# A change to a kernel

A Trainium2 kernel in raw Bass for eight cores. Each change is traced through the code before it is run; then its result is given, and at the end why.

## The inputs

From the reference program:

~~~python
kernel_name = 'mk_sandwich_d1_jaxref_1024_862c37'
def setup_inputs(seed: int = 0):
    np.random.seed(seed)
    _w = jnp.asarray
    def _L0_attn_setup():
        import jax, jax.numpy as jnp
        import numpy as np
        B, T = (4, 4096)
        D_MODEL, N_HEADS = (1024, 16)
        N_SINKS, WINDOW = (4, 512)
        D_HEAD = D_MODEL // N_HEADS
        key = jax.random.key(seed)
        k1, k2, k3, k4, k5 = jax.random.split(key, 5)
        s = D_MODEL ** (-0.5)
        x = jax.random.normal(k1, (B, T, D_MODEL), dtype=jnp.float32)
        Wq = jax.random.normal(k2, (D_MODEL, D_MODEL), dtype=jnp.float32) * s
        Wk = jax.random.normal(k3, (D_MODEL, D_MODEL), dtype=jnp.float32) * s
        Wv = jax.random.normal(k4, (D_MODEL, D_MODEL), dtype=jnp.float32) * s
        Wo = jax.random.normal(k5, (D_MODEL, D_MODEL), dtype=jnp.float32) * s
        return {'x': x, 'Wq': Wq, 'Wk': Wk, 'Wv': Wv, 'Wo': Wo}
    _L0_attn_in = _L0_attn_setup()
    def _L0_ffn_setup():
        import jax, jax.numpy as jnp
        import numpy as np
        def _bitlinear(x, w_latent):
            scale = jax.lax.stop_gradient(jnp.clip(jnp.mean(jnp.abs(w_latent), axis=1, keepdims=True), 1e-05, None))
            tern = jnp.clip(jnp.round(w_latent / scale), -1.0, 1.0)
            w = w_latent + jax.lax.stop_gradient(tern - w_latent)
            return x @ (w * scale).T
        key = jax.random.key(seed)
        ks = jax.random.split(key, 6)
        dim, hidden, rank = (1024, 4096, 16)
        B, S = (4, 4096)
        x = jax.random.normal(ks[0], (B, S, dim), dtype=jnp.float32)
        w_fc = 0.02 * jax.random.normal(ks[1], (hidden, dim), dtype=jnp.float32)
        w_proj = 0.02 * jax.random.normal(ks[2], (dim, hidden), dtype=jnp.float32)
        u = 0.02 * jax.random.normal(ks[3], (hidden, rank), dtype=jnp.float32)
        v = 0.02 * jax.random.normal(ks[4], (rank, dim), dtype=jnp.float32)
        fast_b = jax.random.normal(ks[5], (rank, rank), dtype=jnp.float32)
        gate = jnp.float32(0.05)
        return {'x': x, 'fast_b': fast_b, 'w_fc': w_fc, 'w_proj': w_proj, 'u': u, 'v': v, 'gate': gate}
    _L0_ffn_in = _L0_ffn_setup()
    _d = {
        "L0_attn_x": _L0_attn_in["x"],
        "L0_attn_Wq": _L0_attn_in["Wq"],
        "L0_attn_Wk": _L0_attn_in["Wk"],
        "L0_attn_Wv": _L0_attn_in["Wv"],
        "L0_attn_Wo": _L0_attn_in["Wo"],
        "L0_ffn_fast_b": _L0_ffn_in["fast_b"],
        "L0_ffn_w_fc": _L0_ffn_in["w_fc"],
        "L0_ffn_w_proj": _L0_ffn_in["w_proj"],
        "L0_ffn_u": _L0_ffn_in["u"],
        "L0_ffn_v": _L0_ffn_in["v"],
        "L0_ffn_gate": _L0_ffn_in["gate"],
    }
    _x0 = _d["L0_attn_x"]
    _d["L0_attn_x"] = jax.random.normal(jax.random.fold_in(jax.random.key(seed), 1), (2, 16384, 1024), dtype=_x0.dtype)
    del _x0
    return _d
~~~

## The kernel

This version passes the check below. Parts that the changes do not touch are left out, as marked.

~~~python
import numpy as np
from contextlib import ExitStack
import concourse.bass as bass
import concourse.mybir as mybir
from concourse.bass_utils import run_bass_kernel_spmd
F32 = mybir.dt.float32
BF16 = mybir.dt.bfloat16
FP8 = mybir.dt.float8e4
AF = mybir.ActivationFunctionType
ALU = mybir.AluOpType
AX = mybir.AxisListType
B, T, D = 2, 16384, 1024
HF, R = 4096, 16
NH, DH, SINKS, WIN, CTX = 16, 64, 4, 512, 516
# ... lines 15 to 19 left out
TOK = NIN + NACT
EPS = 1e-5
NEG = -1.0e9
TT = 512
NTILE = TOK // TT
NSUB = TT // 128
NI = TOK // 128
ROWB = TOK - 256
DCN = D // 128
HCN = HF // 128
OCN = D // 128
NFU = HF // 128
NPU = OCN * 4
# ... lines 33 to 53 stand in the diff
    t_x = DI("x", [TOK, D])
    t_ctx = DI("ctx", [CN, D])
# ... lines 56 to 71 left out
    with ExitStack() as octx:
        sbuf = lambda n, s, dt: octx.enter_context(nc.sbuf_tensor(n, s, dt))
        s_fc = sbuf("Sfc", [128, DCN * HF], BF16)
        s_pj = sbuf("Spj", [128, HCN * D], FP8)
        hsc2 = sbuf("hsc2", [128, NFU], F32)
        oscb = sbuf("oscb", [128, D], F32)
        cvec = sbuf("cvecs", [128, 8], F32)
        identb = sbuf("identb", [128, 128], BF16)
        identf = sbuf("identf", [128, 128], F32)
        r2 = sbuf("r2", [128, HCN * TT], BF16)
        xnT = sbuf("xnT", [128, DCN * TT], BF16)
        xs = [sbuf(f"xs{i}", [128, D], F32) for i in range(2)]
        xn = [sbuf(f"xn{i}", [128, D], BF16) for i in range(2)]
        rpp = [sbuf(f"rpp{i}", [128, TT], F32) for i in range(2)]
# ... lines 86 to 93 left out
        wsum = sbuf("wsum", [128, NUNIT], F32)
        thr = sbuf("thr", [128, NFU + OCN], F32)
# ... lines 96 to 114 stand in the diff
            wsl = [asb(f"wsl{i}", [128, DCN * 256], BF16) for i in range(2)]
            QA = asb("QA", [128, 256], BF16)
# ... lines 117 to 136 left out
            with ExitStack() as kctx:
                ksb = lambda n, s, dt: kctx.enter_context(
                    nc.sbuf_tensor(n, s, dt))
# ... lines 140 to 145 left out
        fcb = [octx.enter_context(nc.psum_tensor(f"fcb{i}", [128, 512], F32))
               for i in range(3)]
        pjp = octx.enter_context(nc.psum_tensor("pjp", [128, 1024], F32))
        xp = octx.enter_context(nc.psum_tensor("xp", [128, 1024], F32))
# ... lines 150 to 157 stand in the diff
        us3 = v3(us, R)
        xnT3 = v3(xnT, TT)
        eps_p = cvec[:, 3:4]
# ... lines 161 to 166 stand in the diff
        OT3 = OT[:, 0:DCN * NACT].rearrange("p (c t) -> p c t", t=NACT)
# ... lines 168 to 182 stand in the diff
        d_tr = [sem(f"d_tr{i}") for i in range(3)]
        d_xs = [sem("d_xs0"), sem("d_xs1")]
        d_xt = [sem("d_xt0"), sem("d_xt1")]
        d_xr = [sem("d_xr0"), sem("d_xr1")]
# ... lines 187 to 197 left out
        a_abs = sem("a_abs")
# ... lines 199 to 201 left out
        a_ut = sem("a_ut")
# ... lines 203 to 211 stand in the diff
        v_lst = sem("v_lst")
# ... lines 213 to 223 left out
        v_mx = sem("v_mx")
# ... lines 225 to 235 left out
        p_fc = sem("p_fc")
        a_rl = sem("a_rl")
        v_r2 = sem("v_r2")
        a_r2 = sem("a_r2")
        p_pj = sem("p_pj")
        v_x1 = sem("v_x1")
        a_x1 = sem("a_x1")
        v_xn = sem("v_xn")
        p_xt = sem("p_xt")
        a_xt = sem("a_xt")
        v_y = sem("v_y")
# ... lines 247 to 251 left out
        a_own = sem("a_own")
# ... lines 253 to 273 stand in the diff
                if i == NI - 1:
                    sync.dma_start(dst[:], t_xa[0:128, :]).then_inc(landed,
                                                                    16)
                    return
# ... lines 278 to 297 stand in the diff
                sync.wait_ge(v_out, i + 1)
                sync.dma_start(t_out[i * 128:(i + 1) * 128, :], yy[i % 2][:]
                               ).then_inc(d_out[i % 2], 16)
                if i + 2 < NI:
# ... lines 302 to 309 stand in the diff
                    else:
                        sync.wait_ge(v_pad, 1)
                    sync.dma_start_transpose(
                        PT[:].rearrange("p (c t) -> p c t", t=128), Pb[:]
                    ).then_inc(d_pt, 16)
# ... lines 315 to 319 left out
            sync.dma_start(x0[0], t_x[256:384, :]).then_inc(d_x0[0], 16)
            wload(3)
            sync.dma_start(us[:], t_u[:, :]).then_inc(d_us, 16)
            sync.dma_start(x0[1], t_x[384:512, :]).then_inc(d_x0[1], 16)
            for n in range(4, 7):
                wload(n)
            sync.dma_start(identf[:], t_id[:, :]).then_inc(d_idf, 16)
# ... lines 327 to 354 stand in the diff
                        after_norm2(i + s)
# ... lines 356 to 359 left out
        def _(gp):
            def rows(g):
                if g > 0:
                    gp.wait_ge(v_lnr, g)
# ... lines 364 to 366 left out
            def weights(m, src):
# ... lines 368 to 374 stand in the diff
            rows(1)
# ... lines 376 to 380 left out
            for q in range(4):
                gp.wait_ge(p_k, 2 * q + 2)
                weights(3 * q + 2, piece(t_wv, q))
                gp.wait_ge(p_q, q + 1)
                weights(3 * q + 3, piece(t_wk, q + 1) if q < 3 else
                        piece(t_wo, 0))
                gp.wait_ge(p_v, 2 * q + 2)
# ... lines 388 to 397 left out
            gp.dma_start(t_xa[0:128, :], yA).then_inc(d_xaw, 16)
            gp.wait_ge(v_att, 2)
            gp.dma_start(t_xa[128:129, :], yB[:]).then_inc(d_xaw, 16)
        @block.tensor
        def _(te):
            def turn(i):
                te.wait_ge(v_xn, i + 1)
                if i > 0:
                    te.wait_ge(a_xt, i)
                if i == 2:
                    te.wait_ge(a_ut, 1)
                for dc in range(DCN):
                    tr = te.transpose(pt[:, dc * 128:dc * 128 + 128],
# ... lines 411 to 429 stand in the diff
                mm.then_inc(p_fc, 1)
            def proj_part(i, half, lo, hi, dst):
                j, s = divmod(i, NSUB)
                for hc in range(lo, hi):
                    if s == 0 and half == 0 and j == 0:
                        te.wait_ge(a_r2, hc + 1)
                    elif s == 0 and half == 0:
# ... lines 437 to 445 stand in the diff
                n = 2 * i + half
# ... lines 447 to 452 stand in the diff
                proj_part(i, half, 0, HCN, pjb[half]).then_inc(p_pj, 1)
            def ut(g):
                te.wait_ge(v_us, g + 1)
                te.wait_ge(a_xt, NSUB if g > 0 else 2)
# ... lines 457 to 463 left out
            def low_rank(n):
# ... lines 465 to 467 left out
                for half in range(2):
                    if n > 0:
                        te.wait_ge(v_lr, 2 * (n - 1) + half + 1)
# ... lines 471 to 485 stand in the diff
                    te.wait_ge(a_rl, HCN)
                if q == 4:
                    te.wait_ge(a_osc, 1)
                te.wait_ge(v_thr, NFU // GRP + q + 1)
# ... lines 490 to 547 left out
            def values(q, k):
                w = wt(3 * q + 2)
                te.wait_ge(a_e, 4 * q + 1)
                for kk in range(2):
                    lo = (2 * k + kk) * 128
                    for dc in range(DCN):
                        mm = te.matmul(
                            xh[1 - k][:, kk * 256:kk * 256 + 256],
                            ctxT3[:, dc, lo:lo + 128],
                            w[:, dc * 256:dc * 256 + 256],
                            start=(dc == 0), stop=(dc == DCN - 1))
                if k == 1:
                    te.wait_ge(a_v, 2 * q + 1)
                    for dc in range(DCN):
                        mm = te.matmul(
                            xh[1][0:SINKS, 0:256], ctxT3[:, dc, CS:CN],
                            w[:, dc * 256:dc * 256 + 256],
                            start=(dc == 0), stop=(dc == DCN - 1))
                mm.then_inc(p_v, 1)
            def scores(h):
# ... lines 568 to 570 left out
                if k > 0:
# ... lines 572 to 578 stand in the diff
                                        (k // 2) * WIN + WIN],
# ... lines 580 to 583 left out
            def weighted(h):
# ... lines 585 to 590 stand in the diff
                    te.matmul(xh[1][r, 128:256],
# ... lines 592 to 597 left out
            def row_scores():
                te.wait_ge(a_e, NH)
                for c in range(DCN):
                    mm = te.matmul(xh[0][0:NH, 0:SINKS],
# ... lines 602 to 617 left out
            def outputs(p):
# ... lines 619 to 628 left out
                for c in range(DCN):
                    mm = te.matmul(xh[1][0:1, cols], OT3[:, c, 128:129],
                                   w[:, c * 256:c * 256 + 256],
                                   start=(c == 0), stop=(c == DCN - 1))
                mm.then_inc(p_wo, 1)
            def attend(t):
                if 1 <= t <= NG:
                    ln_turn(t - 1)
                elif T_QUAD <= t < T_LAST:
                    q, s = divmod(t - T_QUAD, QSTEPS)
                    if s < 2:
# ... lines 640 to 647 stand in the diff
                        weighted(4 * q + STEP_O[s])
# ... lines 649 to 659 left out
            for half in range(2):
                mm = te.matmul(pjb[half][0:16, :], fbTg[:],
                               vsb[:, half * 512:half * 512 + 512],
                               start=True, stop=True)
            mm.then_inc(p_g, 1)
# ... lines 665 to 670 left out
            turn(3)
# ... lines 672 to 681 stand in the diff
                    ut(n // GRP + 1)
                if n + 3 < NFU:
                    low_rank(n + 3)
                if n > NFU and n % GRP == 3:
                    out_scale((n - NFU) // 4)
# ... lines 687 to 703 stand in the diff
                            attend(fc_step(j, hc))
# ... lines 705 to 713 stand in the diff
            def settled(inst):
# ... lines 715 to 721 left out
            def rstd1(i):
                sc.wait_ge(v_x1, i + 1)
                rstd(rs1[:, i:i + 1], lv1[:, i:i + 1],
                     mv1[:, 2 * i + 1:2 * i + 2]).then_inc(a_x1, 1)
            def rstd2(i):
                sc.wait_ge(v_y2, i + 1)
                rstd(rs2[:, i:i + 1], lv2[:, i:i + 1],
                     mv2[:, 2 * i + 1:2 * i + 2]).then_inc(a_y2, 1)
            def turned(i):
                s = i % NSUB
                sc.wait_ge(p_xt, i + 1)
                sc.activation(xnT3[:, :, s * 128:s * 128 + 128],
                              pt[:].rearrange("p (c t) -> p c t", t=128),
                              AF.Copy).then_inc(a_xt, 1)
            def relu(j, hc):
                n = HCN * j + hc
                if 1 < n < HCN + 2:
                    sc.wait_ge(a_r2, n - 1)
# ... lines 740 to 746 stand in the diff
                sc.wait_ge(a_rl, hc + 1)
# ... lines 748 to 766 stand in the diff
            def ut_copy(g):
                if g > 1:
                    sc.wait_ge(p_lr, 2 * GRP * (g - 1))
                sc.wait_ge(p_ut, g + 1)
                sc.activation(uTs[0:16, (g % 2) * 512:(g % 2) * 512 + 512],
                              pt[0:16, 0:512], AF.Copy).then_inc(a_ut, 1)
# ... lines 773 to 805 left out
            def values(q, k):
                sc.wait_ge(p_v, 2 * q + k + 1)
                cp = sc.activation(Vt[:, k * 512:k * 512 + 512], xh[1 - k],
                                   AF.Copy)
                if k == 1:
                    cp = sc.activation(VS[:, q * 256:q * 256 + 256],
                                       xh[1][0:SINKS, 0:256], AF.Copy)
                cp.then_inc(a_v, 1)
# ... lines 814 to 842 left out
            def outputs(p):
                if p % 2 == 1:
                    cols = slice((p // 2) * 512, (p // 2) * 512 + 512)
                    sc.wait_ge(p_wo, p + 1)
                    sc.activation(yA[:, cols], xh[0], AF.Copy)
# ... lines 848 to 853 stand in the diff
                    if t > 0:
                        ln_turned(t - 1)
                elif t < T_LAST:
                    q, s = divmod(t - T_QUAD, QSTEPS)
                    if s < 2:
# ... lines 859 to 866 stand in the diff
                        weighted(4 * q + STEP_O[s])
# ... lines 868 to 905 left out
            abssum(5)
# ... lines 907 to 916 stand in the diff
                    out_scale(0)
                if 3 <= n < HCN + 3:
                    relu(0, n - 3)
                    square(n - 3)
# ... lines 921 to 930 stand in the diff
                            rstd2(i - 1)
                        if hc % 4 == 3:
                            attend(fc_step(j, hc))
                for s in range(NSUB):
                    if more and s < 3:
# ... lines 936 to 946 stand in the diff
            own = [0]
            def settled(inst):
                own[0] += 1
# ... lines 950 to 961 stand in the diff
                ve.bn_stats(st6[:, 0:6], rows1(i)[:, 0:512])
                settled(ve.bn_stats(st6[:, 6:12], rows1(i)[:, 512:1024]))
                ve.bn_aggr(mv1[:, 2 * i:2 * i + 2], st6[:]).then_inc(v_x1, 1)
            def apply1(i):
# ... lines 966 to 974 stand in the diff
                stats1(i)
                apply1(i)
            def scaled(i, half):
                n = 2 * i + half
                cols = slice(512 * half, 512 * half + 512)
                if half == 0 and i > 1:
                    ve.wait_ge(d_out[i % 2], 16 * (i // 2))
                if i < NSUB and half == 0:
                    src = held[i]
                    ve.wait_ge(p_early, i + 1)
                else:
                    src = pjb[i % 2] if i < NSUB else pjb[half]
                    ve.wait_ge(p_pj, n + 1)
                ve.tensor_tensor(yy[i % 2][:, cols], src, oscb[:, cols],
                                 ALU.mult).then_inc(v_y, 1)
                ve.wait_ge(v_y, n + 1)
                if half == 0 and i > 0:
                    ve.wait_ge(v_y2, i)
                ve.bn_stats(s2[:, 6 * half:6 * half + 6],
                            yy[i % 2][:, cols]).then_inc(v_st, 1)
            def stats2(i):
                ve.wait_ge(v_st, 2 * i + 2)
                ve.bn_aggr(mv2[:, 2 * i:2 * i + 2], s2[:]).then_inc(v_y2, 1)
            def norm2(i):
                ve.wait_ge(a_y2, i + 1)
                settled(ve.tensor_scalar(yy[i % 2][:], yy[i % 2][:],
                                         mv2[:, 2 * i:2 * i + 1],
                                         rs2[:, i:i + 1],
                                         ALU.subtract, ALU.mult))
            def plus_x(i):
                ve.wait_ge(d_xr[i % 2], 16 * (i // 2 + 1)
                           + (16 if i == NI - 2 else 0))
                ve.tensor_tensor(yy[i % 2][:], yy[i % 2][:], xr[i % 2][:],
                                 ALU.add).then_inc(v_out, 1)
# ... lines 1009 to 1017 stand in the diff
                if g < NFU // GRP:
# ... lines 1019 to 1022 left out
                    ve.tensor_tensor(hsc2[:, c], thr[:, c], thr[:, c],
                                     ALU.mult).then_inc(v_thr, 1)
# ... lines 1025 to 1027 left out
                    ve.tensor_tensor(
# ... lines 1029 to 1032 left out
                        ALU.mult).then_inc(v_us, 1)
                else:
# ... lines 1035 to 1040 left out
                    ve.tensor_scalar(nthr[:, q:q + 1], thr[:, q:q + 1], -1.0,
                                     None, ALU.mult).then_inc(v_thr, 1)
                ve.wait_ge(v_thr, g + 1)
            def cut(n):
                g = n // GRP
# ... lines 1046 to 1054 stand in the diff
                if n < NFU:
                    for half in range(2):
# ... lines 1057 to 1075 stand in the diff
                settled(ve.bn_stats(ast6[0:n, 6:12], src[:, 512:1024]))
                ve.bn_aggr(amv[0:n, 2 * g:2 * g + 2],
# ... lines 1078 to 1108 left out
            def row_scores():
# ... lines 1110 to 1115 left out
                ve.tensor_scalar(nmx[0:NH, 1:2], nmx[0:NH, 0:1], 0.125, None,
                                 ALU.mult).then_inc(v_mx, 1)
                ve.wait_ge(a_e, NH + 1)
                settled(ve.reciprocal(nmx[0:NH, 3:4], nmx[0:NH, 2:3]))
                ve.tensor_scalar(pB[:], sB[:, 4:8], nmx[0:NH, 3:4], None,
                                 ALU.mult).then_inc(v_pn, 1)
            def residual(k, y, x):
# ... lines 1123 to 1126 left out
                settled(ve.tensor_scalar(y, y, amv[0:n, 2 * g:2 * g + 1],
                                         ars[0:n, g:g + 1], ALU.subtract,
                                         ALU.mult))
# ... lines 1130 to 1136 stand in the diff
                    if s in STEP_S:
                        scores(4 * q + STEP_S[s])
                elif t == T_LAST:
                    row_scores()
                elif t == T_NORM:
                    residual(0, yA, xA)
                elif t == T_NORM + 1:
                    residual(1, yB[:], xB)
# ... lines 1145 to 1154 left out
            cut(1)
# ... lines 1156 to 1169 stand in the diff
                            scaled(i - 1, 1)
# ... lines 1171 to 1178 left out
                for s in range(NSUB):
                    if j == 0 and s == 0:
                        ve.wait_ge(a_osc, 2)
                        scaled(0, 0)
                    if more and s < 3:
                        norm1(i + 4 + s)
                        if s == 2:
# ... lines 1186 to 1197 stand in the diff
            scaled(NI - 1, 1)
# ... lines 1199 to 1202 left out
def _stage_inputs(L0_attn_x, Wq, Wk, Wv, Wo, fast_b, w_fc, w_proj, u, v, gate):
# ... lines 1204 to 1209 left out
    shared = {
        "wq": _stw(Wq),
        "wk": _stw(Wk),
# ... lines 1213 to 1219 stand in the diff
        "fbT": np.ascontiguousarray(np.asarray(fast_b, np.float32).T),
        "gate": np.full((R, 1), np.asarray(gate, np.float32), np.float32),
        "cvec": np.tile(np.array([[1.0, 0.5, -0.5, EPS, 2.0, -1.0, 0, 0]],
# ... lines 1223 to 1264 left out
~~~

## The check

Each version is built for the chip and then run in the instruction-level simulator with its race detector on. The run must end, and the outputs must be finite and agree with the reference within bounds. A version can fail by a data race, a semaphore race, a deadlock, NaN or inf, wrong values, a read of memory that it has not written, or a refusal by the build. The simulator fills memory that was never written with NaN and refuses most reads of bytes that still belong to an earlier tile.

## Change 1, to the kernel above

~~~diff
--- before.py
+++ after.py
@@ -33,21 +33,36 @@
 NUNIT = NFU + NPU
 GRP = 4
 NSLOT = 9
-AHEAD = 8
+NRING9 = 49
+SLOT = [n % NSLOT if n < NRING9 else (7, 8, 0, 1, 2, 3)[(n - NRING9) % 6]
+        for n in range(NUNIT)]
+TURN_OF = [SLOT[:n].count(SLOT[n]) for n in range(NUNIT)]
+USERS = [[n for n in range(NUNIT) if SLOT[n] == k] for k in range(NSLOT)]
+AFTER = {n: m for u in USERS for n, m in zip(u, u[1:])}
+XROWS = {11: 0, 13: 1, 15: 2, 17: 3}
+XTURN = 36
+SUMS = [[u for u in range(8, NUNIT)
+         if u - (8 if u < NRING9 else 5) == n] for n in range(NUNIT)]
+CHUNKS = [[] for n in range(NUNIT)]
+for c in range(24):
+    CHUNKS[36 + 3 * c // 4 if c < 16 else 48 + 3 * (c - 16) // 2].append(c)
+LATE = range(24, HCN)
+STATS = {25: 4, 26: 5, 27: 6, 28: 7}
 NG = 6
 GROWS = [128, 128, 128, 128, 128, 5]
 CA, CB, CS, CN = 512, 640, 641, 645
 T_QUAD = NG + 1
-QSTEPS = 17
+QSTEPS = 13
 T_LAST = T_QUAD + 4 * QSTEPS
 T_WO = T_LAST + 3
 T_NORM = T_WO + 4
-STEP_S = {3: 0, 8: 1, 11: 2, 14: 3}
-STEP_O = {7: 0, 10: 1, 13: 2, 16: 3}
+STEP_S = {3: 0, 6: 1, 8: 2, 10: 3}
+STEP_D = {4: 0, 7: 1, 9: 2, 11: 3}
+STEP_O = {7: 0, 9: 1, 11: 2, 12: 3}
 def fc_step(j, hc):
-    return 4 + 16 * (j - 1) + hc // 4
+    return 16 * (j - 2) + hc // 4 - 1
 def proj_step(j, s, half):
-    return s if j == 0 else 4 + 16 * (j - 1) + 8 + 2 * s + half
+    return 16 * (j - 2) + 7 + 2 * s + half
 def build_nc():
     nc = bass.Bass("TRN2", target_bir_lowering=False)
     DI = lambda n, s: nc.dram_tensor(n, s, F32, kind="ExternalInput")
@@ -96,19 +111,23 @@
         nthr = sbuf("nthr", [128, NFU + OCN], F32)
         rthr = sbuf("rthr", [128, NFU], F32)
         xy = [sbuf(f"xy{i}", [128, D], F32) for i in range(4)]
+        with ExitStack() as rctx:
+            r2b = rctx.enter_context(
+                nc.sbuf_tensor("r2b", [128, HCN * TT], BF16))
         with ExitStack() as pctx:
             psb = lambda n, s, dt: pctx.enter_context(nc.sbuf_tensor(n, s, dt))
-            stg = xy + [psb(f"stg{i}", [128, D], F32) for i in range(3)] + xs
-            below = [psb(f"below{i}", [128, D], BF16) for i in range(2)]
-            tern = [psb(f"tern{i}", [128, D], BF16) for i in range(3)]
-            absd = psb("absd", [128, D], BF16)
+            us = psb("us", [128, NFU * R], F32)
+            uTs = psb("uTs", [16, 2 * GRP * 128], BF16)
+            gfold = psb("gfold", [16, D], BF16)
             usd = psb("usd", [128, 2 * GRP * R], BF16)
-            uTs = psb("uTs", [16, 2 * GRP * 128], BF16)
-            us = psb("us", [128, NFU * R], F32)
-            gfold = psb("gfold", [16, D], BF16)
             fbTf = psb("fbTf", [16, R], F32)
             fbTg = psb("fbTg", [16, R], F32)
             gatef = psb("gatef", [16, 1], F32)
+            tern = [psb(f"tern{i}", [128, D], BF16) for i in range(3)]
+            stg = xy + [psb(f"stg{i}", [128, D], F32) for i in range(3)] + xs
+            below = [psb(f"below{i}", [128, D], BF16) for i in range(2)]
+            absd = psb("absd", [128, D], FP8)
+            tern8 = [psb(f"ternp{i}", [128, D], FP8) for i in range(3)]
         with ExitStack() as actx:
             asb = lambda n, s, dt: actx.enter_context(nc.sbuf_tensor(n, s, dt))
             ctxT = asb("ctxT", [128, DCN * CN + 2], BF16)
@@ -150,8 +169,8 @@
         pt = octx.enter_context(nc.psum_tensor("pt", [128, 1024], BF16))
         pjb = [pjp[:, 0:512], pjp[:, 512:1024]]
         xh = [xp[:, 0:512], xp[:, 512:1024]]
+        late = [pjb[0], pjb[1], pt[:].bitcast(F32)]
         held = [xh[0], xh[1], fcb[0][:], fcb[1][:]]
-        tbank = [b.bitcast(BF16) for b in pjb]
         xb = [b.bitcast(BF16) for b in xh]
         v3 = lambda t, w: t[:].rearrange("p (c t) -> p c t", t=w)
         sfc3 = v3(s_fc, HF)
@@ -161,6 +180,10 @@
         vsb = r2[0:16, 4 * D:6 * D].bitcast(F32)
         x0 = [r2[:, 2 * D * k:2 * D * k + 2 * D].bitcast(F32)
               for k in range(2)]
+        xe = [s_pj[:, 4 * D * k:4 * D * k + 4 * D].bitcast(F32)
+              for k in range(NSUB)]
+        xne = [oscb[:, k * D // 2:(k + 1) * D // 2].bitcast(BF16)
+               for k in range(2)]
         xr = xy[0:2]
         yy = xy[2:4]
         ctxT3 = ctxT[:, 0:DCN * CN].rearrange("p (c t) -> p c t", t=CN)
@@ -168,15 +191,18 @@
         yA = ctxT[:, 0:2 * D].bitcast(F32)
         xA = ctxT[:, 2 * D:4 * D].bitcast(F32)
         xB = wsl[0][0:1, :].bitcast(F32)
-        def spj_cols(n):
-            q, k = divmod(n - NFU, 4)
-            return s_pj[:].rearrange("p (c o) -> p c o", o=D)[
-                :, 8 * k:8 * k + 8, q * 128:q * 128 + 128]
+        spj_pair = s_pj[:].bitcast(BF16).rearrange("p (c o) -> p c o", o=D)
+        spj_even = s_pj[:].rearrange("p (c o e) -> p c e o", o=D, e=2)
+        def squares(j):
+            return r2b if j == 1 else r2
+        def xn_of(i):
+            return xne[i - 6] if i in (6, 7) else xn[i % 2][:]
         sem = lambda n: octx.enter_context(nc.semaphore(n))
         d_cst = sem("d_cst")
         d_cv = sem("d_cv")
         d_w = sem("d_w")
         d_us = sem("d_us")
+        d_xe = [sem(f"d_xe{i}") for i in range(NSUB)]
         d_idf = sem("d_idf")
         d_x0 = [sem("d_x00"), sem("d_x01")]
         d_stg = [sem(f"d_stg{i}") for i in range(NSLOT)]
@@ -203,9 +229,7 @@
         v_ab = sem("v_ab")
         p_lr = sem("p_lr")
         v_lr = sem("v_lr")
-        p_un = sem("p_un")
         p_early = sem("p_early")
-        a_ev = sem("a_ev")
         p_osc = sem("p_osc")
         a_osc = sem("a_osc")
         v_zero = sem("v_zero")
@@ -253,21 +277,25 @@
         block = octx.enter_context(nc.Block())
         @block.sync
         def _(sync):
+            def turned(m):
+                if m < NFU:
+                    sync.dma_start_transpose(
+                        sfc3[:, :, m * 128:m * 128 + 128], tern[m % 3][:]
+                    ).then_inc(d_tr[m % 3], 16)
+                else:
+                    q, k = divmod(m - NFU, 4)
+                    sync.dma_start_transpose(
+                        spj_pair[:, 4 * k:4 * k + 4, q * 128:q * 128 + 128],
+                        tern8[m % 3][:].bitcast(BF16)
+                    ).then_inc(d_tr[m % 3], 16)
             def wload(n):
-                m = n - NSLOT
-                if m >= 0:
-                    sync.wait_ge(v_ab, m + 1)
-                    if m < NFU:
-                        sync.dma_start_transpose(
-                            sfc3[:, :, m * 128:m * 128 + 128], tern[m % 3][:]
-                        ).then_inc(d_tr[m % 3], 16)
                 if n < NFU:
                     src = t_wfc[n * 128:(n + 1) * 128, :]
                 else:
                     q, k = divmod(n - NFU, 4)
                     src = t_wpj[q * 128:(q + 1) * 128, k * D:(k + 1) * D]
-                sync.dma_start(stg[n % NSLOT][:], src).then_inc(
-                    d_stg[n % NSLOT], 16)
+                sync.dma_start(stg[SLOT[n]][:], src).then_inc(
+                    d_stg[SLOT[n]], 16)
             def load(dst, i, landed):
                 if i >= NI - 2:
                     sync.wait_ge(d_xaw, 32)
@@ -278,20 +306,22 @@
                 sync.dma_start(dst[:], t_x[i * 128:(i + 1) * 128, :]
                                ).then_inc(landed, 16)
                 if i == NI - 2:
-                    sync.wait_ge(landed, 16 * (i // 2 + (landed is not
-                                                         d_xs[0])))
+                    sync.wait_ge(landed, 16 * (i // 2 - 2 if landed is d_xs[0]
+                                               else i // 2 + 1))
                     sync.dma_start(dst[0:1, :], t_xa[128:129, :]
                                    ).then_inc(landed, 16)
+            def turn(i):
+                s = i % NSUB
+                sync.dma_start_transpose(
+                    xnT3[:, :, s * 128:s * 128 + 128], xn_of(i)
+                ).then_inc(d_xt[i % 2], 16)
             def after_norm1(i):
                 if i >= NI:
                     return
                 sync.wait_ge(v_xn, i + 1)
                 if i % NSUB == 0:
                     sync.wait_ge(p_fc, HCN * (i // NSUB))
-                s = i % NSUB
-                sync.dma_start_transpose(
-                    xnT3[:, :, s * 128:s * 128 + 128], xn[i % 2][:]
-                ).then_inc(d_xt[i % 2], 16)
+                turn(i)
                 if i + 2 < NI:
                     load(xs[i % 2], i + 2, d_xs[i % 2])
             def after_norm2(i):
@@ -302,8 +332,8 @@
                     load(xr[i % 2], i + 2, d_xr[i % 2])
             def attend(t):
                 q, s = divmod(t - T_QUAD, QSTEPS)
-                if 0 <= q < 4 and s in STEP_S:
-                    h = 4 * q + STEP_S[s]
+                if 0 <= q < 4 and s in STEP_D:
+                    h = 4 * q + STEP_D[s]
                     sync.wait_ge(v_pn, h + 1)
                     if h > 0:
                         sync.wait_ge(p_o, h)
@@ -327,28 +357,44 @@
             sync.wait_ge(v_xn, 1)
             wload(7)
             sync.wait_ge(v_xn, 2)
-            for n in range(8, NUNIT):
-                wload(n)
-            sync.wait_ge(v_ab, NUNIT - 2)
-            load(xs[0], 4, d_xs[0])
-            sync.wait_ge(v_ab, NUNIT - 1)
-            load(xs[1], 5, d_xs[1])
-            sync.wait_ge(v_ab, NUNIT)
-            load(xr[0], 0, d_xr[0])
-            load(xr[1], 1, d_xr[1])
+            wload(8)
+            for m in range(NUNIT):
+                sync.wait_ge(v_ab, m + 1)
+                turned(m)
+                if m in AFTER:
+                    wload(AFTER[m])
+                if m in XROWS:
+                    k = XROWS[m]
+                    sync.dma_start(xe[k], t_x[512 + 128 * k:640 + 128 * k, :]
+                                   ).then_inc(d_xe[k], 16)
+                if m == XTURN:
+                    sync.wait_ge(v_xn, 2 * NSUB)
+                    sync.wait_ge(p_fc, HCN)
+                    for k in range(NSUB):
+                        turn(NSUB + k)
+                if m == USERS[7][-1]:
+                    load(xs[0], 8, d_xs[0])
+                if m == USERS[8][-1]:
+                    load(xs[1], 9, d_xs[1])
+                if m == USERS[1][-1]:
+                    load(xr[1], 1, d_xr[1])
+                if m == USERS[0][-1]:
+                    load(xr[0], 0, d_xr[0])
             for j in range(NTILE):
                 i = NSUB * j
+                if j > 1:
+                    attend(fc_step(j, 3))
                 if j > 0:
-                    attend(fc_step(j, 3))
                     after_norm2(i - 1)
+                if j > 1:
                     for hc in range(7, HCN, 4):
                         attend(fc_step(j, hc))
                 for s in range(NSUB):
-                    if s < 3:
+                    if j > 0 and s < 3:
                         after_norm1(i + 4 + s)
                         if s == 2:
                             after_norm1(i + 7)
-                    if j > 0:
+                    if j > 1:
                         attend(proj_step(j, s, 0))
                         attend(proj_step(j, s, 1))
                     if s < 3:
@@ -368,7 +414,7 @@
                 gp.dma_start(wsl[m % 2][:], src).then_inc(d_wt[m % 2], 16)
             piece = lambda t, q: t[q * 128:(q + 1) * 128, :]
             gp.dma_start(identb[:], t_id[:, :]).then_inc(d_cst, 16)
-            gp.wait_ge(p_un, NPU)
+            gp.wait_ge(p_pj, 4 * NSUB)
             rows(0)
             gp.dma_start(mask[:], t_mw[:, :]).then_inc(d_msk, 16)
             gp.dma_start(msB[:], t_ms[:, :]).then_inc(d_msk, 16)
@@ -411,19 +457,23 @@
                                       xn[i % 2][:, dc * 128:dc * 128 + 128],
                                       identb[:])
                 tr.then_inc(p_xt, 1)
+            def rows_in(j):
+                te.wait_ge(d_xt[0], 32 * j)
+                te.wait_ge(d_xt[1], 32 * j)
             def fc(j, hc):
                 n = HCN * j + hc
-                if 2 < n < HCN + 3:
-                    te.wait_ge(a_rl, n - 2)
-                elif n > 2:
+                if j == 0:
+                    if n > 2:
+                        te.wait_ge(a_rl, n - 2)
+                    te.wait_ge(d_tr[hc % 3], 16 * (hc // 3 + 1))
+                elif n - 3 >= HCN:
                     te.wait_ge(v_r2, n - 2 - HCN)
-                if j == 0:
-                    te.wait_ge(d_tr[hc % 3], 16 * (hc // 3 + 1))
-                if j == 1 and hc < 3:
-                    te.wait_ge((a_osc, v_y, v_y)[hc], (2, 5, 7)[hc])
+                if j == 2 and hc < 3:
+                    te.wait_ge((v_y, a_osc, v_y)[hc], (7, 2, 5)[hc])
+                bank = late[hc % 3] if j == 1 else fcb[n % 3][:, 0:TT]
                 for dci in range(DCN):
                     mm = te.matmul(
-                        fcb[n % 3][:, 0:TT],
+                        bank,
                         s_fc[:, dci * HF + hc * 128:dci * HF + hc * 128 + 128],
                         xnT[:, dci * TT:(dci + 1) * TT],
                         start=(dci == 0), stop=(dci == DCN - 1))
@@ -437,9 +487,10 @@
                         te.wait_ge(v_r2, HCN * (j - 1) + hc + 1)
                     mm = te.matmul(
                         dst,
-                        r2[:, hc * TT + s * 128:hc * TT + s * 128 + 128],
-                        s_pj[:, hc * D + half * 512:
-                             hc * D + half * 512 + 512],
+                        squares(j)[:, hc * TT + s * 128:
+                                   hc * TT + s * 128 + 128],
+                        spj_even[:, hc // 2, hc % 2,
+                                 half * 512:half * 512 + 512],
                         start=(hc == 0), stop=(hc == HCN - 1))
                 return mm
             def proj(i, half):
@@ -447,6 +498,8 @@
                 if i < NSUB:
                     if i > 1:
                         te.wait_ge(v_y, n - 3)
+                    else:
+                        te.wait_ge(v_r2, HCN)
                     proj_part(i, 1, 0, HCN, pjb[i % 2]).then_inc(p_pj, 2)
                     return
                 te.wait_ge(v_y, n - 1)
@@ -471,15 +524,9 @@
                     te.matmul(xh[half], uTs[0:16, c:c + 128],
                               gfold[0:16, half * 512:half * 512 + 512],
                               start=True, stop=True).then_inc(p_lr, 1)
-            def unit(n):
-                if n > NFU + 1:
-                    te.wait_ge(a_ev, n - NFU - 1)
-                te.wait_ge(v_ab, n + 1)
-                for blk in range(DCN):
-                    cols = slice(blk * 128, blk * 128 + 128)
-                    mm = te.transpose(tbank[n % 2][:, cols],
-                                      tern[n % 3][:, cols], identb[:])
-                mm.then_inc(p_un, 1)
+            def weights_in(n):
+                for m in range(n - 3, n):
+                    te.wait_ge(d_tr[m % 3], 16 * (m // 3 + 1))
             def out_scale(q):
                 if q == 0:
                     te.wait_ge(d_idf, 16)
@@ -572,7 +619,7 @@
                     te.wait_ge(a_e, h)
                 if k == 1:
                     te.wait_ge(a_v, 2 * q + 2)
-                if k == 2:
+                if k == 3:
                     te.wait_ge(a_o, 2 * q + 1)
                 qa = QA[r, (k // 2) * 128:(k // 2) * 128 + 128]
                 te.matmul(xh[0], qa, KT[r, (k // 2) * WIN:
@@ -585,6 +632,8 @@
                 q, k = divmod(h, 4)
                 r = slice(64 * (h % 2), 64 * (h % 2) + 64)
                 te.wait_ge(d_pt, 16 * (h + 1))
+                if k < 3:
+                    te.wait_ge(v_mx, h + 2)
                 if k == 0:
                     te.wait_ge(a_v, 2 * q + 2)
                 for kc in range(4):
@@ -640,8 +689,8 @@
                         keys(q, s)
                     elif s == 2:
                         queries(q)
-                    elif s in (5, 6):
-                        values(q, s - 5)
+                    elif s in (4, 5):
+                        values(q, s - 4)
                     elif s in STEP_S:
                         scores(4 * q + STEP_S[s])
                     elif s in STEP_O:
@@ -672,10 +721,12 @@
             low_rank(1)
             te.wait_ge(a_xt, NSUB)
             for n in range(NUNIT):
-                if n >= NFU:
-                    unit(n)
                 if 2 <= n < HCN + 2:
                     fc(0, n - 2)
+                for hc in CHUNKS[n]:
+                    if hc == 0:
+                        rows_in(1)
+                    fc(1, hc)
                 if n == 0:
                     low_rank(2)
                 if n == 1 or (n > 1 and n % GRP == 0 and n + 4 < NFU):
@@ -687,17 +738,18 @@
                 if n >= NFU + 16:
                     m = n - NFU - 16
                     if m == 0:
-                        te.wait_ge(a_ev, 16)
+                        weights_in(NFU + 16)
                     mm = proj_part(m // 4, 0, m % 4 * 8, m % 4 * 8 + 8,
                                    held[m // 4])
                     if m % 4 == 3:
                         mm.then_inc(p_early, 1)
-            te.wait_ge(a_ev, NPU)
+            for hc in LATE:
+                fc(1, hc)
+            weights_in(NUNIT)
             for j in range(NTILE):
                 i = NSUB * j
-                if j > 0:
-                    te.wait_ge(d_xt[0], 32 * j)
-                    te.wait_ge(d_xt[1], 32 * j)
+                if j > 1:
+                    rows_in(j)
                     for hc in range(HCN):
                         fc(j, hc)
                         if hc % 4 == 3:
@@ -705,9 +757,11 @@
                 for s in range(NSUB):
                     if j > 0:
                         proj(i + s, 0)
+                    if j > 1:
                         attend(proj_step(j, s, 0))
                     proj(i + s, 1)
-                    attend(proj_step(j, s, 1))
+                    if j > 1:
+                        attend(proj_step(j, s, 1))
         @block.scalar
         def _(sc):
             own = [0]
@@ -740,7 +794,8 @@
                 elif n > 1:
                     sc.wait_ge(v_r2, n - 1 - HCN)
                 sc.wait_ge(p_fc, n + 1)
-                sc.activation(rpp[n % 2][:], fcb[n % 3][:, 0:TT], AF.Relu,
+                bank = late[hc % 3] if j == 1 else fcb[n % 3][:, 0:TT]
+                sc.activation(rpp[n % 2][:], bank, AF.Relu,
                               scale=(hsc2 if j > 0 else thr)[:, hc:hc + 1]
                               ).then_inc(a_rl, 1)
             def square(hc):
@@ -748,19 +803,17 @@
                 sc.activation(r2[:, hc * TT:(hc + 1) * TT], rpp[hc % 2][:],
                               AF.Square).then_inc(a_r2, 1)
             def abssum(n):
-                sc.wait_ge(d_stg[n % NSLOT], 16 * (n // NSLOT + 1))
+                sc.wait_ge(d_stg[SLOT[n]], 16 * (TURN_OF[n] + 1))
                 if n > 0:
                     sc.wait_ge(a_abs, n)
-                sc.activation(absd[:], stg[n % NSLOT][:], AF.Abs,
-                              accum_out=wsum[:, n:n + 1]).then_inc(a_abs, 1)
-            def evac(n):
-                sc.wait_ge(p_un, n - NFU + 1)
-                sc.activation(spj_cols(n),
-                              tbank[n % 2].rearrange("p (c t) -> p c t",
-                                                     t=128),
-                              AF.Copy, saturate=False).then_inc(a_ev, 1)
+                sc.activation(absd[:], stg[SLOT[n]][:], AF.Abs,
+                              accum_out=wsum[:, n:n + 1],
+                              saturate=False).then_inc(a_abs, 1)
             def out_scale(half):
                 sc.wait_ge(p_osc, 4 * half + 4)
+                if half == 0:
+                    sc.wait_ge(d_xt[0], 32)
+                    sc.wait_ge(d_xt[1], 32)
                 sc.activation(oscb[:, half * 512:half * 512 + 512],
                               fcb[2][:, 0:512], AF.Copy,
                               scale=8.0).then_inc(a_osc, 1)
@@ -848,6 +901,8 @@
                     sc.activation(yB[:, cols], xh[1][0:1, :],
                                   AF.Copy).then_inc(a_wo, 1)
             def attend(t):
+                if t < 0:
+                    return
                 if t <= NG:
                     if t < NG:
                         norm_rstd(t, GROWS[t])
@@ -859,8 +914,8 @@
                         keys(q, s)
                     elif s == 2:
                         queries(q)
-                    elif s in (5, 6):
-                        values(q, s - 5)
+                    elif s in (4, 5):
+                        values(q, s - 4)
                     elif s in STEP_S:
                         scores(4 * q + STEP_S[s])
                     elif s in STEP_O:
@@ -907,10 +962,12 @@
             abssum(6)
             abssum(7)
             for n in range(NUNIT):
-                if n + AHEAD < NUNIT:
-                    abssum(n + AHEAD)
-                if n >= NFU:
-                    evac(n)
+                for hc in CHUNKS[n - 1] if n > 0 else ():
+                    relu(1, hc)
+                if n in STATS:
+                    rstd1(STATS[n])
+                for u in SUMS[n]:
+                    abssum(u)
                 if n == 1:
                     ut_copy(1)
                 if n == NFU + 15:
@@ -921,10 +978,14 @@
                 if n > 1 and n % GRP == 0 and n + 4 < NFU:
                     ut_copy(n // GRP + 1)
             out_scale(1)
+            for hc in LATE:
+                relu(1, hc)
             for j in range(NTILE):
                 i = NSUB * j
-                more = j + 1 < NTILE
-                if j > 0:
+                more = 0 < j < NTILE - 1
+                if j == 1:
+                    rstd2(i - 1)
+                if j > 1:
                     for hc in range(HCN):
                         relu(j, hc)
                         if hc == 3:
@@ -936,11 +997,12 @@
                         rstd1(i + 4 + s)
                         if s == 2:
                             rstd1(i + 7)
-                    if j > 0:
+                    if j > 1:
                         attend(proj_step(j, s, 0))
                     if s < 3:
                         rstd2(i + s)
-                    attend(proj_step(j, s, 1))
+                    if j > 1:
+                        attend(proj_step(j, s, 1))
             rstd2(NI - 1)
         @block.vector
         def _(ve):
@@ -950,12 +1012,16 @@
                 inst.then_inc(v_own, 1)
                 ve.wait_ge(v_own, own[0])
             def rows1(i):
-                return x0[i - 2] if i in (2, 3) else xs[i % 2][:]
+                if i in (2, 3):
+                    return x0[i - 2]
+                return xe[i - 4] if 4 <= i < 8 else xs[i % 2][:]
             def stats1(i):
                 if i in (2, 3):
                     ve.wait_ge(d_x0[i - 2], 16)
+                elif 4 <= i < 8:
+                    ve.wait_ge(d_xe[i - 4], 16)
                 else:
-                    ve.wait_ge(d_xs[i % 2], 16 * (i // 2 + (i < 2))
+                    ve.wait_ge(d_xs[i % 2], 16 * (1 if i < 2 else i // 2 - 2)
                                + (16 if i == NI - 2 else 0))
                 if i > 0:
                     ve.wait_ge(v_x1, i)
@@ -966,9 +1032,9 @@
                 ve.wait_ge(a_x1, i + 1)
                 if 1 < i < 6:
                     ve.wait_ge(p_xt, i - 1)
-                elif i > 1:
+                elif i > 7:
                     ve.wait_ge(d_xt[i % 2], 16 * (i // 2 - 2))
-                ve.tensor_scalar(xn[i % 2][:], rows1(i),
+                ve.tensor_scalar(xn_of(i), rows1(i),
                                  mv1[:, 2 * i:2 * i + 1], rs1[:, i:i + 1],
                                  ALU.subtract, ALU.mult).then_inc(v_xn, 1)
             def norm1(i):
@@ -1009,9 +1075,13 @@
             def square(j, hc):
                 n = HCN * j + hc
                 ve.wait_ge(a_rl, n + 1)
-                ve.tensor_tensor(r2[:, hc * TT:(hc + 1) * TT],
-                                 fcb[n % 3][:, 0:TT], rpp[n % 2][:],
-                                 ALU.mult).then_inc(v_r2, 1)
+                if j == 1 and hc in (0, LATE[0]):
+                    m = NFU if hc == 0 else NUNIT
+                    for k in range(m - 3, m):
+                        ve.wait_ge(d_tr[k % 3], 16 * (k // 3 + 1))
+                bank = late[hc % 3] if j == 1 else fcb[n % 3][:, 0:TT]
+                ve.tensor_tensor(squares(j)[:, hc * TT:(hc + 1) * TT], bank,
+                                 rpp[n % 2][:], ALU.mult).then_inc(v_r2, 1)
             def group(g):
                 ve.wait_ge(a_abs, GRP * g + GRP)
                 c = slice(GRP * g, GRP * g + GRP)
@@ -1046,9 +1116,7 @@
                 if n % GRP == 0 and n >= NFU:
                     group(g)
                 c = n if n < NFU else NFU + g - NFU // GRP
-                if n >= NFU + 3:
-                    ve.wait_ge(p_un, n - NFU - 2)
-                elif n > 2:
+                if n > 2:
                     ve.wait_ge(d_tr[n % 3], 16 * (n // 3))
                 if n > 1:
                     ve.wait_ge(v_ab, n - 1)
@@ -1057,19 +1125,21 @@
                         cols = slice(half * 512, half * 512 + 512)
                         ve.wait_ge(p_lr, 2 * n + half + 1)
                         ve.scalar_tensor_tensor(
-                            below[n % 2][:, cols], stg[n % NSLOT][:, cols],
+                            below[n % 2][:, cols], stg[SLOT[n]][:, cols],
                             nthr[:, c:c + 1], xh[half], ALU.is_lt,
                             ALU.subtract).then_inc(v_lr, 1)
                     ve.wait_ge(v_lr, 2 * n + 2)
                 else:
                     settled(ve.tensor_scalar(below[n % 2][:],
-                                             stg[n % NSLOT][:],
+                                             stg[SLOT[n]][:],
                                              nthr[:, c:c + 1], None,
                                              ALU.is_lt))
-                ve.scalar_tensor_tensor(tern[n % 3][:], stg[n % NSLOT][:],
+                dst, sat = ((tern[n % 3][:], None) if n < NFU else
+                            (tern8[n % 3][:], False))
+                ve.scalar_tensor_tensor(dst, stg[SLOT[n]][:],
                                         thr[:, c:c + 1], below[n % 2][:],
-                                        ALU.is_gt,
-                                        ALU.subtract).then_inc(v_ab, 1)
+                                        ALU.is_gt, ALU.subtract,
+                                        saturate=sat).then_inc(v_ab, 1)
             def stats(g, src):
                 n = src.shape[0]
                 ve.bn_stats(ast6[0:n, 0:6], src[:, 0:512])
@@ -1130,7 +1200,7 @@
                 ve.wait_ge(d_act, 16 * (k + 1))
                 ve.tensor_tensor(y, y, x, ALU.add).then_inc(v_att, 1)
             def attend(t):
-                if t < NG:
+                if 0 <= t < NG:
                     ln(t)
                 elif T_QUAD <= t < T_LAST:
                     q, s = divmod(t - T_QUAD, QSTEPS)
@@ -1156,14 +1226,27 @@
             for n in range(NUNIT):
                 if n > 1 and n % GRP == 0 and n + 4 < NFU:
                     group(n // GRP + 1)
+                for hc in CHUNKS[n - 1] if n > 0 else ():
+                    square(1, hc)
                 if n + 2 < NUNIT:
                     cut(n + 2)
                 if n == 0:
                     group(1)
+                if n + 1 in STATS:
+                    stats1(STATS[n + 1])
+                if n in STATS:
+                    apply1(STATS[n])
+            for hc in LATE:
+                square(1, hc)
             for j in range(NTILE):
                 i = NSUB * j
-                more = j + 1 < NTILE
-                if j > 0:
+                more = 0 < j < NTILE - 1
+                if j == 1:
+                    scaled(i - 1, 1)
+                    stats2(i - 1)
+                    norm2(i - 1)
+                    plus_x(i - 1)
+                if j > 1:
                     for hc in range(HCN):
                         square(j, hc)
                         if hc == 1:
@@ -1186,12 +1269,13 @@
                             norm1(i + 7)
                     if j > 0 or s > 0:
                         scaled(i + s, 0)
-                    if j > 0:
+                    if j > 1:
                         attend(proj_step(j, s, 0))
                     if s < 3:
                         scaled(i + s, 1)
                         stats2(i + s)
-                    attend(proj_step(j, s, 1))
+                    if j > 1:
+                        attend(proj_step(j, s, 1))
                     if s < 3:
                         norm2(i + s)
                         plus_x(i + s)
@@ -1213,7 +1297,8 @@
         "wv": _stw(Wv),
         "wo": _stw(Wo),
         "wfc": np.ascontiguousarray(np.asarray(w_fc, np.float32)),
-        "wpj": np.ascontiguousarray(np.asarray(w_proj, np.float32)),
+        "wpj": np.ascontiguousarray(np.asarray(w_proj, np.float32).reshape(
+            D, HCN // 2, 2, 128).transpose(0, 1, 3, 2).reshape(D, HF)),
         "u": np.ascontiguousarray(np.asarray(u, np.float32).reshape(
             NFU, 128, R).transpose(1, 0, 2).reshape(128, NFU * R)),
         "v": np.ascontiguousarray(np.asarray(v, np.float32)),
~~~

### Trace

1. Hunks in order.
   - Constants: `SLOT`, `TURN_OF`, `AFTER`, `XROWS`, `CHUNKS`, `STATS` and a 13-step attention quad.
   - Memory: `r2b` aliases the preamble region, `absd` becomes FP8, `tern8` is new.
   - Views: `late` on `pjb` and `pt`, `xe` on `s_pj`, `xne` on `oscb`, paired FP8 views of `s_pj`.
   - Sync: transposes go through `turned(m)`, loads through `AFTER`, rows 4..7 move early.
   - gpsimd: the start gate becomes `p_pj`.
   - Tensor: `unit` is gone, tile 1 uses `late`, attention waits move.
   - Scalar: `evac` is gone, `abssum` is rescheduled.
   - Vector: `square(1,hc)` and norms 4..7 run in the preamble.
   - Host: `wpj` is permuted.

2. Slots. Units 0..48 use n%9; 49..54 use 7,8,0,1,2,3, whose previous users are 43..48. Slots 4, 5 and 6 end at units 40, 41 and 42. `abssum(49)` runs at n=44, and its slot reopens with `cut(43)` at vector n=41. `abssum(63)` runs at n=58; slot 0 reopens with `cut(57)` at n=55, and `cut(60)` at vector n=58 needs `a_abs` 64, which that scalar step supplies. No cycle.

3. Does `r2b` overwrite live data? Offsets in bytes: us 0, uTs 2048, gfold 4096, usd 6144, the small tensors to about 6560, tern to 12704, stg4..6 to 24992, below to 29088, absd to 30112, tern8 to 33184.
   - Chunk hc writes at 1024*hc. Chunk 0 is squared at vector n=37, after `cut(31)` consumed the last `p_lr`, so us, uTs and gfold are dead.
   - tern is still read by DMA transposes; `square(1,0)` waits on `d_tr` for units 29..31, counts 160, 176, 176.
   - Chunk 12 reaches stg4 at n=46; `cut(40)` ran at n=38 and `abssum(40)` was covered by a group wait.
   - Chunk 23 ends at 24576, below stg6's end and before `below`.
   - Chunk 24 waits for transposes 61..63. Closed.

4. Could a `d_tr` count be met by another transpose? `cut(n)` waits `16 * (n // 3)` before writing its buffer, and transpose n needs `v_ab` n+1, so m+3 is never in flight with m. The Trainium skill's DMA page warns about two DMAs sharing a semaphore; this serialisation answers it. All crossbar transposes stay on sync, one stream.

5. Space. Preamble growth is absd -1024 and tern8 +3072, so +2048. The printed resident tensors come to 177,760 bytes; the preamble is about 33,160, giving 210,920. The Trainium skill gives about 208 KiB usable, 212,992. Beside the preamble, the remainder for the left-out small statistics tensors is about 1,900 bytes; the moments and rstd columns named in the code need about 1.1 KB. It probably fits, but the sum cannot be completed.

6. Rows 4..7. `xe[k]` takes bytes 4096k of `s_pj`, loaded after m=11,13,15,17. `apply1(7)` runs at vector n=28. The first writer of those bytes is transpose 32, which needs `v_ab` 33 from `cut(32)` at n=30. `xn[0]` for i=4 waits `p_xt` 3. Rows 6 and 7 use `oscb`; `out_scale(0)` waits both `d_xt` at 32 before writing it, which covers both halves.

7. `XTURN`. After v_ab 37, sync waits `v_xn` 8 (n=28) and `p_fc` 32 (tensor n=33). Tensor reaches `rows_in(1)` at n=36, needing 32 on each `d_xt`: turns 4,6 and 5,7. Vector at n=36 needs no transpose beyond 35. No cycle. `hsc2` is complete, since group 7 ran at n=24.

8. Banks. Tile 1 uses pjb0, pjb1, and pt as 512 fp32, exactly one bank. fc n=35 waits `v_r2` 1, so bank 0's square is done. pt's last reader is `ut_copy(7)`, which precedes `low_rank` for units 28..31. `proj` for i=0,1 waits `v_r2` 32, freeing pjb. For j=2, n=64,65,66 hit fcb 1,2,0: waits 7, `a_osc` 2 and 5 match `scaled(3,0)`, the scale copy and `scaled(2,0)`.

9. Relu and square pacing: relu n=34 waits `v_r2` 1 and relu n=45 waits 12, with two chunks in the fullest steps. Vector supplies these in the same or an earlier step. The late chunks follow `out_scale(1)`, whose `p_osc` 8 comes at tensor n=63.

10. Layout. A transpose gives pair (p, C, o) = columns 2(128C+p)+e of the permuted row. The host puts w[o, 256C+128e+p] there. `spj_even[:, hc//2, hc%2]` reads hc = 2C+e. Row sums are unchanged within a unit group. Half 0 needs q 0..3, units 32..47, and `weights_in(48)` waits for 45..47. Correct.

11. Operands. fp8 was already the moving operand; the stride of two elements lies within a partition. The transpose sees 2-byte data. `saturate` on `scalar_tensor_tensor` was not used before; nothing printed rejects it. `absd` narrows only the discarded output, while `wsum` stays fp32.

12. Row loads. i=8 expects `d_xs` 32: the first load plus this one. With NI=32, i=30 expects 16*13+16 = 224, matching 13 loads and the extra row. xr needs 256 for i=30, 16 loads. Tile 0 tail: `scaled(3,1)`, `rstd2(3)` and `after_norm2(3)` all appear at j=1.

13. Does attention overwrite `r2b` early? `p_pj` reaches 8 after tile 0 and 16 after tile 1, so the gate `4 * NSUB` follows the last `r2b` read. Steps start at -1; every printed handler skips it.

14. Quad order on tensor: S0 at 3, values 4 and 5, S1 6, O0 7, S2 8, O1 9, S3 10, O2 11, O3 12; no key collides. For k < 3 `weighted(h)` waits `v_mx` h+2, so vector has taken the maximum of the next head before the shared bank xh[1] is written. The wait on `a_o` 2q+1 moves to S3, before O2 reuses the output columns and after O1. D1 at 7 needs `p_o` 1 from O0, which of head 1 needs only S1's maximum; D3 at 11 needs `p_o` 3 from O2. No cycle. What the left-out score code reads after `v_mx` is not shown.

15. Deadline. The last attention step is 67; `load(xs[0], 30)` is issued at j=6, s=0, where the step count is 71. The wait on `d_xaw` 32 can be met.

16. Forecast: a pass. The riskiest access is the vector write of `r2b` over tern and tern8, closed by the `d_tr` waits in `square`. Residual doubt lies in the SBUF total and the left-out score lines.

Verdict before the run: it passes the check (chance of passing: 77 in 100).

### Result

The version passed the check. It also gave the right result on a Trainium2 chip.

## Why change 1 passed

A near version deadlocked:

~~~text
DeadlockException: Deadlock detected!
simulate(): machine quiescent with 5 timeline(s) still parked — deadlock:
  Core 0: PE waits for DVE, DVE waits for PE.
  Core 0: PE is stuck at I-2773 (EventSemaphore, just before kernel.py:640): v_mx (Sem166) is 1 and must be >= 2. DVE I-8819 (TensorScalarPtr, kernel.py:1170) would add 1, but comes 5 instructions after I-8814, where DVE is stuck; 15 more instructions would add to it.
  Core 0: DVE is stuck at I-8814 (EventSemaphore, just before kernel.py:1166): p_s (Sem165) is 1 and must be >= 2. PE I-2821 (Matmult, kernel.py:628) would add 1, but comes 48 instructions after I-2773, where PE is stuck; 11 more instructions would add to it.
[cut]
~~~

From that version to this one:

~~~diff
--- before.py
+++ after.py
@@ -690,6 +690,6 @@
                     elif s == 2:
                         queries(q)
-                    elif s in (5, 6):
-                        values(q, s - 5)
+                    elif s in (4, 5):
+                        values(q, s - 4)
                     elif s in STEP_S:
                         scores(4 * q + STEP_S[s])
@@ -915,6 +915,6 @@
                     elif s == 2:
                         queries(q)
-                    elif s in (5, 6):
-                        values(q, s - 5)
+                    elif s in (4, 5):
+                        values(q, s - 4)
                     elif s in STEP_S:
                         scores(4 * q + STEP_S[s])
~~~

The place most easily broken is the 13-step attention quad. In the tensor and scalar `attend` handlers `values` is tested before `STEP_S` in one `elif` chain, so a shared step number silently drops `scores`. With `STEP_S = {3: 0, 6: 1, 8: 2, 10: 3}`, the printed `elif s in (4, 5): values(q, s - 4)` leaves step 6 to `scores(4 * q + 1)`. On the tensor queue, keys take 0 and 1, queries 2, values 4 and 5, scores 3, 6, 8, 10 and weighted 7, 9, 11, 12: no number is used twice.

The near version had `elif s in (5, 6)`. Step 6 then ran `values(q, 1)` on the tensor and scalar queues, while the vector handler, which has no `values` branch, still expected head 1. At step 7 `weighted(0)` waits `v_mx, h + 2`, that is 2. The message shows exactly this: PE holds at `v_mx` 1, DVE holds at `p_s` 1 needing 2, and the next `p_s` increment, PE I-2821 (likely `scores(2)` at step 8), lies 48 instructions behind I-2773.

The rule comes from the code and the message: an increment queued behind a blocked wait on the same engine cannot release it. The simulator run passed, and a separate chip run gave the right result.

The trace in hindsight. Step 14 decided it: it listed the tensor steps, found that "no key collides", and followed `v_mx` h+2 to the next head's scores. It did not recount the scalar handler, whose printed branches agree.

Step 12 is false in "xr needs 256 for i=30": `plus_x` waits 16*(15+1)+16 = 272. The 256 is the wait between the two loads in `load`.

Step 5 could not complete the SBUF total because declarations are left out; the successful build settles it. Step 14 left open what the unprinted score code reads after `v_mx`, and step 11 whether `saturate` is accepted; the pass settles both for this version. NI = 32 in step 12 rests on constants not printed.

To carry over. When a step schedule of an `elif` chain is compressed, list the step numbers of every branch for each engine and check that none is claimed twice, since an earlier branch silently drops a later one while another engine still waits for it.
